# A change to a kernel

A Trainium2 kernel in raw Bass. Each change is traced through the code before it is run; then its result is given, and at the end why.

## The inputs

The reference program's inputs, by name, type and shape:

~~~text
L0_attn_x: float32 [2, 1024, 128]
L0_attn_Wq: float32 [128, 128]
L0_attn_bq: float32 [128]
L0_attn_Wk: float32 [128, 1024]
L0_attn_bk: float32 [1024]
L0_attn_Wv: float32 [128, 1024]
L0_attn_bv: float32 [1024]
L0_attn_Wo: float32 [1024, 128]
L0_attn_bo: float32 [128]
L0_attn_Wc: float32 [8, 64]
L0_ffn_group_centroids: float32 [8, 128]
L0_ffn_expert_centroids: float32 [32, 128]
L0_ffn_bias: float32 [32]
L0_ffn_wg: float32 [32, 128, 256]
L0_ffn_wu: float32 [32, 128, 256]
L0_ffn_wd: float32 [32, 256, 128]
L0_ffn_sg: float32 [128, 256]
L0_ffn_su: float32 [128, 256]
L0_ffn_sd: float32 [256, 128]
~~~

## The kernel

This version passes the check below. Parts that the changes do not touch are left out, as marked.

~~~python
from contextlib import ExitStack
import concourse.bass as bass
from concourse import mybir
F32 = mybir.dt.float32
F32R = mybir.dt.float32r
BF16 = mybir.dt.bfloat16
U32 = mybir.dt.uint32
I32 = mybir.dt.int32
ALU = mybir.AluOpType
ACT = mybir.ActivationFunctionType
AX = mybir.AxisListType
P = 128
B, T, D = 2, 1024, 128
NT = B * T // P
HT = T // P
E, G, K = 32, 8, 4
EG = E // G
KG = G // 2
HID = 256
HC = HID // P
CAP = int(B * T / E * K * 1.25)
PAIR = 2 * CAP
PT = PAIR // P
NPAIR = E // 2
SLOTS = E * CAP
SKIP = 2 * SLOTS
DX = D + 8
X_TOK, X_EXP = D, D + 1
RES = K * B * T
LAYER = 2 * RES
NH, LAT, HD = 16, 64, 8
HG = 4
NG = NH // HG
RW = 32
R0 = 2
VW = LAT + 1
SCALE = 1.0 / 8.0
NEG = -1.0e30
C_ID, C_TRI, C_CS, C_I8, C_I32 = 0, 128, 256, 512, 520
C_SQ, C_LQ, C_SK, C_LK, C_S2, C_L2, C_EPS, C_ONE = 552, 553, 554, 555, 556, 557, 558, 560
C_TOK, C_EID, C_K, C_N = 688, 704, 709, 713
ROWS = [(i, c, min(512, (i + 1) * P) if c == 0 else (i - 3) * P) for i in range(HT) for c in range(1 + i // 4)]
NS = 2 * len(ROWS)
CHUNKS = [(j, j * P, 512 - j * P, 0) for j in range(4)] + \
         [(j, max(512, j * P), 1024 - max(512, j * P), 1) for j in range(8)]
NC = len(CHUNKS)
# ... lines 47 to 60 stand in the diff
    x_t = x.rearrange("b (n p) d -> p (b n) d", p=P)
    out_t = out.rearrange("b (n p) d -> p (b n) d", p=P)
    with ExitStack() as ctx:
        def sb(name, shape, dt=F32):
            return ctx.enter_context(nc.sbuf_tensor(name, shape, dt))
        def sem(name):
            return ctx.enter_context(nc.semaphore(name))
        PS = ctx.enter_context(nc.psum_tensor("PS", [P, 8, 512], F32))
        def flat(b0, n):
            return PS[:, b0:b0 + n, :].rearrange("p b n -> p (b n)")
        cst = sb("cst", [P, C_N])
        identb = sb("identb", [P, P], BF16)
        trib = sb("trib", [P, P], BF16)
        onesb = sb("onesb", [P, P], BF16)
        causS = sb("causS", [P, P], BF16)
        xs = sb("xs", [P, NT, D])
        xn = sb("xn", [P, NT, DX])
        xnT = sb("xnT", [P, NT * P])
        cen = sb("cen", [G + E, D])
        cenn = sb("cenn", [G + E, D])
        cenT = sb("cenT", [P, G + E])
        csq = sb("csq", [G + E, 4])
        ebb = sb("ebb", [P, E])
# ... lines 84 to 89 left out
        rn = sb("rn", [P, HT])
        gs = sb("gs", [P, HT, G])
        es = sb("es", [P, HT, E])
        v8 = sb("v8", [P, HT, 8])
        i8 = sb("i8", [P, HT, 8], U32)
        idf = sb("idf", [P, HT, K])
        eif = sb("eif", [P, HT, K])
        gm = sb("gm", [P, HT, G])
        pen = sb("pen", [P, HT, G])
        mk = sb("mk", [P, HT, E])
        sel = sb("sel", [P, NT, E], BF16)
        gd = sb("gd", [P, 2, HT, K])
        ge = sb("ge", [P, 2, HT, K])
        gsum = sb("gsum", [P, HT])
        pos = sb("pos", [P, HT * K])
        over = sb("over", [P, HT * K])
        keep = sb("keep", [P, HT * K])
        slf = sb("slf", [P, HT * K])
        gate = sb("gate", [P, 2, HT * K])
        sidx = sb("sidx", [P, 2, HT * K], I32)
# ... lines 110 to 171 left out
        oh, pc, geq = parts(yg[:].rearrange("p t k d -> p (t k d)"), 0, *[(HT * K * E, "p (n e) -> p n e", dict(e=E))] * 2,
                            (HT * KG * G, "p (n e) -> p n e", dict(e=G)))
# ... lines 174 to 194 left out
        xnT_ready = sem("xnT_ready")
        sc_ready = sem("sc_ready")
        sc_read = sem("sc_read")
        sel_ready = sem("sel_ready")
        gd_ready = sem("gd_ready")
        ge_ready = sem("ge_ready")
        cum_ready = sem("cum_ready")
        slot_ready = sem("slot_ready")
# ... lines 203 to 250 left out
        ident = cst[:, C_ID:C_ID + P]
# ... lines 252 to 254 left out
        def _(sp):
            sp.dma_start(cst[:], consts).then_inc(s_const, 16)
            for h in range(4):
                sp.dma_start(xs[:, 4 * h:4 * h + 4, :], x_t[:, 4 * h:4 * h + 4, :]).then_inc(s_x, 16)
            sp.dma_start(cen[0:G, :], gcen).then_inc(s_cen, 16)
            sp.dma_start(cen[G:G + E, :], ecen).then_inc(s_cen, 16)
            sp.dma_start(ebb[:], ebias.partition_broadcast(P)).then_inc(s_cen, 16)
# ... lines 262 to 325 left out
                sp.wait_ge(s_fill, 64)
                sp.wait_ge(s_filly, 32)
                for h in range(HG):
                    sp.dma_start(Kz[Gi % 2][RW * h:RW * h + RW, h, :].bitcast(F32),
                                 Kn[RW * h:RW * h + RW, :].bitcast(F32)).then_inc(kz_ready, 16)
            sp.wait_ge(wo_x, 2 * HT)
            expert_pairs(1)
            for q, (t0, t1) in enumerate(LAST):
                for t in range(2 * q, 2 * q + 2):
                    results(1, 0, t)
                sp.dma_start(yh[:, t0:t1], ybuf[(HT + t0) * P * K:(HT + t1) * P * K]
                             .rearrange("(t p k) d -> p t k d", k=K, p=P)).then_inc(gath_h[q], 16)
            for t in (0, 1, 2, 3, 8, 9, 10, 11, 4, 5, 6, 7, 12, 13, 14, 15):
                if HT <= t < HT + LAST_PE:
                    sp.wait_ge(last_x, t - HT + 1)
                else:
                    sp.wait_ge(comb, NT + 1 + (t if t < HT else t - LAST_PE))
                sp.dma_start(out_t[:, t, :], xs[:, t, :]).then_inc(s_out, 16)
            sp.wait_ge(s_out, 16 * NT)
        @block.gpsimd
        def _(pool):
# ... lines 347 to 360 stand in the diff
            def heads(Gi, zero):
                for n in range(SLOT):
                    N = SLOT * Gi + n
                    if n % NC in DIAG:
                        pool.wait_ge(exp_done, N + 1)
                        block_ = pT[:, N % 4, 0:P]
                        nc.gpsimd.affine_select(out=block_, in_=block_, pattern=[[1, P]], compare_op=ALU.is_ge, fill=zero,
                                                base=0, channel_multiplier=-1).then_inc(mask_done, 1)
                    elif Gi in G_SCAT:
                        tk = (Gi - G_SCAT[0]) * HG * (NC - len(DIAG)) + n // NC * (NC - len(DIAG)) + n % NC - DIAG[3] - 1
                        scatter_one(1, 0, tk // K, tk % K)
            def results(L):
                pool.wait_ge(s_filly, 32)
                if L:
                    pool.wait_ge(comb, NT)
                with pool.Fori(0, NPAIR // 2) as it:
                    for j in range(2):
                        for a, tiles in enumerate(((0, 1), (2, 3, 4))):
                            pool.wait_ge(y_sb, it * 4 + (2 * NPAIR * L + 2 * j + a + 3))
                            pool.sem_inc(y_begun, 1)
                            for t in tiles:
# ... lines 382 to 390 left out
            scatter(1, 1, 0, HT)
            results(1)
        @block.scalar
        def _(act):
            act.wait_ge(s_const, 16)
            act.wait_ge(s_cen, 48)
            nc.scalar.activation(cenn[:], cen[:], ACT.Square, accum_out=csq[:, 0:1]).then_inc(s_act, 1)
            act.wait_ge(s_act, 1)
            nc.scalar.activation(csq[:, 1:2], csq[:, 0:1], ACT.Sqrt).then_inc(s_cn, 1)
            n_tables = [0]
            def load_table(function):
                nc.scalar.activation(table[:, n_tables[0]:n_tables[0] + 1], cst[0:1, C_ONE:C_ONE + 1], function)
                n_tables[0] += 1
            def ln_std_dev(r):
                load_table(ACT.Sqrt)
                act.wait_ge(ln_stat, r + 1)
                nc.scalar.activation(std[:], mv[:, :, 1], ACT.Sqrt, bias=cst[:, C_EPS:C_EPS + 1])
                nc.scalar.activation(dev[:], mv[:, :, 1], ACT.Sqrt, scale=float(D)).then_inc(ln_std, 1)
            def ln_scaled(r, H):
                for q in range(2):
                    act.wait_ge(xnT_ps, 2 * r + q + 1)
# ... lines 412 to 420 stand in the diff
                    for c in range(HC):
                        n = 8 * L + 2 * q + c
                        act.wait_ge(sh_gu, n + 1)
                        if n >= 4:
                            act.wait_ge(sh_h, n - 3)
                        nc.scalar.activation(sil[q % 2][:, c, :], PS[:, 2 + c, :], ACT.Silu).then_inc(sh_sil, 1)
            def experts(L):
                turned(L, 0, 0)
                with act.Fori(0, NPAIR // 2 - 1) as it:
                    for j in range(2):
                        pair(L, it, j)
                for j in range(2):
                    pair(L, NPAIR // 2 - 1, j)
            def turned(L, it, j):
                act.wait_ge(xeT_ps, it * 2 + (NPAIR * L + j + 1))
                nc.scalar.activation(xeT[j][:], flat(0, 2)[:, 0:PAIR], ACT.Copy).then_inc(xeT_sb, 1)
            def pair(L, it, j):
                for a in range(2):
                    for c in range(HC):
                        act.wait_ge(gu_ready, it * 8 + (4 * NPAIR * L + 4 * j + 2 * a + c + 1))
                        act.wait_ge(h_ready, it * 8 + (4 * NPAIR * L + 4 * j + 2 * a + c + 1))
                        nc.scalar.activation(sil[a][:, c, 0:CAP], PS[:, 2 + c, 0:CAP], ACT.Silu).then_inc(sil_ready, 1)
                if not (isinstance(it, int) and j):
                    turned(L, it + j, 1 - j)
            def q_round(Gi):
# ... lines 446 to 448 left out
                nc.scalar.activation(Qn[:], flat(0, 2), ACT.Identity, scale=cst[:, C_SQ:C_SQ + 1]).then_inc(tq_ready, 1)
            def k_round(Gi):
# ... lines 451 to 453 left out
                nc.scalar.activation(Kn[:], flat(2, 2), ACT.Identity, scale=cst[:, C_SK:C_SK + 1]).then_inc(tq_ready, 1)
# ... lines 455 to 465 left out
            def heads(Gi):
                if Gi == G_LN1:
                    ln_std_dev(3)
                for n in range(SLOT):
                    N = SLOT * Gi + n
                    if n == AT_QK + 1 and Gi + 1 < B * NG:
                        q_round(Gi + 1)
                    if n == AT_QK + 2 and Gi + 1 < B * NG:
                        k_round(Gi + 1)
                    if n == AT_TR + 1 and Gi == G_LN1:
                        ln_scaled(3, 1)
                    if n == AT_CNT and Gi == G_ROUTE:
                        gates(2)
# ... lines 479 to 482 left out
                    nc.scalar.activation(pT[:, N % 4, 0:w], PS[:, 4 + N % 2, 0:w], ACT.Exp).then_inc(exp_done, 1)
# ... lines 484 to 486 left out
                    act.wait_ge(yt_ps, n + 1)
                    if n >= 2:
                        act.wait_ge(wo_ps, n - 1)
                    nc.scalar.activation(yT[i % 2][:, 0:512], PS[:, 2 * (i % 2), :], ACT.Copy).then_inc(yt_a, 1)
            for H in range(2):
                ln_std_dev(H)
                ln_scaled(H, H)
                gates(H)
            shared(0)
            experts(0)
            ln_std_dev(2)
            ln_scaled(2, 0)
            for b in range(B):
                if b == 0:
                    q_round(0)
                    k_round(0)
                    load_table(ACT.Exp)
                values(b)
                for g in range(NG):
                    heads(NG * b + g)
                out_rows(b)
# ... lines 508 to 513 stand in the diff
                if t < LAST_PE:
                    if t in dict(LAST):
                        act.wait_ge(gath_h[[t0 for t0, t1 in LAST].index(t)], 16)
                    for k in range(K):
                        ins = nc.scalar.activation(yh[:, t, k, :], yh[:, t, k, :], ACT.Copy,
                                                   scale=gate[:, 1, t * K + k:t * K + k + 1])
                    ins.then_inc(term, 1)
                if t:
                    act.wait_ge(total, t)
                    nc.scalar.activation(xs[:, HT + t - 1, :], PS[:, (t - 1) % 4, 0:D], ACT.Copy).then_inc(last_x, 1)
        @block.vector
        def _(dve):
            n_dve = [0]
            def link(ins):
                n_dve[0] += 1
                ins.then_inc(s_dve, 1)
                dve.wait_ge(s_dve, n_dve[0])
            tt, ts, stt = nc.vector.tensor_tensor, nc.vector.tensor_scalar, nc.vector.scalar_tensor_tensor
            nc.vector.memset(wcT[:], 0.0).then_inc(s_zero, 1)
            nc.vector.memset(M[:], 0.0)
            nc.vector.memset(mxp[:], -3.0e38)
            nc.vector.memset(wqx[:], 0.0)
            nc.vector.memset(wkx[:], 0.0)
            nc.vector.memset(bqf[:], 0.0)
            link(nc.vector.memset(bkf[:], 0.0))
            nc.vector.memset(bkf[:, :, 0:R0], 1.0)
            nc.vector.memset(ones2[:].bitcast(F32), 1.0)
            nc.vector.memset(xn[:, :, D:DX], 0.0)
            nc.vector.memset(st[:], 0.0)
            nc.vector.memset(mv[:], 0.0).then_inc(h_ready, 2)
            nc.vector.memset(rn[:], 0.0).then_inc(y_sb, 2)
            nc.vector.memset(rec[:], 0.0).then_inc(y_ps, 2)
            nc.vector.memset(gsum[:], 0.0)
# ... lines 547 to 549 left out
            nc.vector.tensor_copy(trib[:], cst[:, C_TRI:C_TRI + P])
            nc.vector.tensor_copy(onesb[:], cst[:, C_ONE:C_ONE + P])
            link(nc.vector.tensor_copy(causS[:], cst[:, C_CS:C_CS + P]))
            nc.vector.memset(rstd[:], 0.0).then_inc(s_cst, 1)
            dve.wait_ge(s_cn, 1)
            link(ts(csq[:, 2:3], csq[:, 1:2], 1e-12, None, ALU.max))
            link(nc.vector.reciprocal(csq[:, 3:4], csq[:, 2:3]))
            ts(cenn[:], cen[:], csq[:, 3:4], None, ALU.mult).then_inc(s_cnn, 1)
            dve.wait_ge(s_ct, 1)
            nc.vector.tensor_copy(cenT[:], PS[:, 6, 0:G + E]).then_inc(s_ctc, 1)
            def fold():
                dve.wait_ge(s_w, N_W)
                dve.wait_ge(s_wk, 1)
                for r in range(3):
                    c = slice(R0 + HD * r, R0 + HD * r + HD)
                    ts(wqx[:, :, c], wq_in[:], SCALE, None, ALU.mult)
                    ts(bqf[:, :, c], bq2[:], SCALE, None, ALU.mult)
                    nc.vector.tensor_copy(wkx[:, :, c], PS[:, 6, 0:P].rearrange("p (h d) -> p h d", d=HD))
                    link(nc.vector.tensor_copy(bkf[:, :, c], PS[0:2, 7, 0:P].rearrange("p (h d) -> p h d", d=HD)))
                nc.vector.tensor_copy(brow[:], PS[0:1, 7, P:2 * P])
                for src, dst in ((bqf, bqx), (bkf, bkx)):
                    f = src[:].rearrange("p h r -> p (h r)")
                    link(ts(bqs[:].bitcast(F32R), f, cst[0:2, C_S2:C_S2 + 1], None, ALU.mult))
                    link(stt(dst[:], f, cst[0:2, C_L2:C_L2 + 1], bqs[:], ALU.mult, ALU.add))
                nc.vector.memset(rstd[:], 0.0).then_inc(s_ax, 1)
            def ln(r, H):
                t0 = H * HT
                if r != 5:
                    for t in range(HT):
                        ins = nc.vector.bn_stats(st[:, t, :], xs[:, t0 + t, :])
                    link(ins)
                for t in range(HT):
                    ins = nc.vector.bn_aggr(mv[:, t, :], st[:, t, :])
                ins.then_inc(ln_stat, 1)
                dve.wait_ge(ln_std, r + 1)
                link(nc.vector.reciprocal(rstd[:], std[:]))
                link(tt(rn[:], dev[:], rstd[:], ALU.mult))
                link(ts(rn[:], rn[:], 1e-12, None, ALU.max))
                nc.vector.reciprocal(rn[:], rn[:])
                if r >= 2:
                    dve.wait_ge(scat, 64 * 16)
# ... lines 591 to 654 stand in the diff
                        n = 8 * L + 2 * q + c
                        dve.wait_ge(sh_sil, n + 1)
                        if n >= 4:
                            dve.wait_ge(sh_y, (n - 4) // 2 + 1)
                        tt(hb[q % 2][:, c, :], sil[q % 2][:, c, :], PS[:, 4 + c, :], ALU.mult).then_inc(sh_h, 1)
                    if q:
                        shared_x(L, q - 1)
                shared_x(L, 3)
            def shared_x(L, q):
                dve.wait_ge(sh_y, 4 * L + q + 1)
                xq = xs[:, 4 * q:4 * q + 4, :].rearrange("p t d -> p (t d)")
                stt(xq, PS[:, 6 + q % 2, :], 0.5, xq, ALU.mult, ALU.add).then_inc(sh_x, 1)
            def result_rows(L, it, j):
                def step(i):
                    return it * 8 + (4 * NPAIR * L + 4 * j + i)
                dve.wait_ge(x_in[j], it * 16 + (16 * NPAIR // 2 * L + 16))
                tt(hit[:], xe[j][:, :, X_EXP:X_EXP + K], eid[:].unsqueeze(2).broadcast_to([P, PT, K]), ALU.is_equal)\
                    .then_inc(idx_step, 1)
                dve.wait_ge(idx_step, step(1))
                ts(eid[:], eid[:], 2.0, None, ALU.add)
                tt(hit[:], hit[:], cst[:, C_K:C_K + K].unsqueeze(1).broadcast_to([P, PT, K]), ALU.mult).then_inc(idx_step, 1)
                dve.wait_ge(idx_step, step(2))
                nc.vector.tensor_reduce(kth[:], hit[:], AX.X, ALU.add).then_inc(idx_step, 1)
                dve.wait_ge(idx_step, step(3))
                if L or not isinstance(it, int) or it:
                    dve.wait_ge(y_out[j], it * (16 * PT) + 16 * PT * NPAIR // 2 * L)
                stt(yidx[:, j, :], kth[:], float(LAYER * (L + 1)), xe[j][:, :, X_TOK], ALU.add, ALU.subtract)\
                    .then_inc(idx_step, 1)
                dve.wait_ge(idx_step, step(4))
            def experts(L):
                link(nc.vector.tensor_copy(eid[:], cst[:, C_EID:C_EID + PT]))
# ... lines 686 to 688 left out
            def two_pairs(L, it):
                for j in range(2):
                    result_rows(L, it, j)
                    for a in range(2):
                        for c in range(HC):
# ... lines 694 to 696 left out
                            tt(hb[a][:, c, 0:CAP], sil[a][:, c, 0:CAP], PS[:, 4 + c, 0:CAP], ALU.mult)\
# ... lines 698 to 707 left out
            def combine(L, H):
                for t0 in range(0, HT, 4):
                    combine_tiles(H, yg, range(t0, t0 + 4), lambda t: dve.wait_ge(gath[t], 16 * (2 * L + H + 1)))
                dve.wait_ge(comb, HT * (2 * L + H + 1))
            def combine_tiles(H, y, tiles, wait_results):
                n, first = len(tiles), n_dve[0] + 1
                for k in range(K):
                    for i, t in enumerate(tiles):
# ... lines 716 to 720 left out
                        ins = stt(xt, y[:, t, k, :], gate[:, H, t * K + k:t * K + k + 1], xt, ALU.mult, ALU.add)
# ... lines 722 to 726 left out
            def qk_parts(Gi):
                for q, (dst, col) in enumerate(((Qn, C_LQ), (Kn, C_LK))):
                    dve.wait_ge(tq_ready, 2 * Gi + q + 1)
                    stt(dst[:], flat(2 * q, 2), cst[:, col:col + 1], dst[:].bitcast(F32), ALU.mult, ALU.add)\
                        .then_inc(qk_split, 1)
            def row_max(Gi, s):
# ... lines 733 to 735 left out
                nc.vector.tensor_reduce(mxp[:, i, c, 2 * hp:2 * hp + 2], PS[:, 2 * hp:2 * hp + 2, 0:w], AX.X, ALU.max)\
                    .then_inc(smax, 1)
            def max_parts(Gi):
                dve.wait_ge(smax, NS * Gi + NS)
                link(tt(mxm[:], mxp[:, :, 0, :], mxp[:, :, 1, :], ALU.max))
                if Gi:
                    dve.wait_ge(mt_ready, Gi)
                link(ts(M[:, :, :, 0].bitcast(F32R), mxm[:], -1.0, None, ALU.mult))
                stt(M[:, :, :, 1].bitcast(F32R), mxm[:], -1.0, M[:, :, :, 0], ALU.mult, ALU.subtract)\
                    .then_inc(m_ready, 1)
            def q_with_max(Gi):
                dve.wait_ge(mt_ready, Gi + 1)
                tt(Qc[Gi % 2][:], flat(0, 2), Qn[:].bitcast(F32), ALU.add).then_inc(qc_ready, 1)
            def normalise(Gi, hh, half):
                X = HG * Gi + hh
                dve.wait_ge(pv_done, SLOT * Gi + NC * hh + (4 if half == 0 else NC))
                o = PS[:, 6 + half, :].rearrange("p (t l) -> p t l", l=P)
                link(nc.vector.reciprocal(rec[:, half], o[:, :, LAT:VW]))
                h = (Gi % NG) * HG + hh
                tt(os_[:, 4 * half:4 * half + 4, h * LAT:(h + 1) * LAT], o[:, :, 0:LAT],
                   rec[:, half].broadcast_to([P, 4, LAT]), ALU.mult).then_inc(norm_done, 1)
            def value_ones(b):
                if b:
                    dve.wait_ge(wo_ps, HT)
                nc.vector.memset(area_v[:, HT * NH * VW:], 0.0)
                nc.vector.memset(vs[:, :, :, LAT:VW], 1.0).then_inc(v_ones, 1)
            def heads(Gi):
                if Gi == G_LN1:
                    ln(3, 1)
                for n in range(SLOT):
                    if n % NC == 7:
                        normalise(Gi, n // NC, 0)
                    if n % NC == 3 and n > NC:
                        normalise(Gi, n // NC - 1, 1)
                    if Gi + 1 < B * NG:
                        if n == AT_SPLIT:
                            qk_parts(Gi + 1)
                        if AT_S0 <= n < AT_MAX:
                            row_max(Gi + 1, n - AT_S0)
                        if n == AT_MAX:
                            max_parts(Gi + 1)
                        if n == AT_QC:
                            q_with_max(Gi + 1)
# ... lines 779 to 785 stand in the diff
                    n = HT * b + i
                    dve.wait_ge(yt_ps, n + 1)
                    if n >= 2:
                        dve.wait_ge(wo_ps, n - 1)
                    nc.vector.tensor_copy(yT[i % 2][:, 512:1024], PS[:, 2 * (i % 2) + 1, :]).then_inc(yt_d, 1)
                    if i:
                        add_x(b, i - 1)
                    if b and i > 1:
                        stats(i - 2)
                add_x(b, HT - 1)
                dve.wait_ge(wo_x, HT * (b + 1))
                if b:
                    stats(HT - 2)
                    link(stats(HT - 1))
            def stats(i):
                dve.wait_ge(wo_x, HT + i + 1)
                return nc.vector.bn_stats(st[:, i, :], xs[:, HT + i, :])
            def add_x(b, i):
                dve.wait_ge(wo_ps, HT * b + i + 1)
                xt = xs[:, HT * b + i, :]
                tt(xt, PS[:, 6 + i % 2, 0:D], xt, ALU.add).then_inc(wo_x, 1)
            route_steps = (route_scores, route_groups, route_experts, route_hot, route_slots)
            dve.wait_ge(s_x, 64)
# ... lines 809 to 815 stand in the diff
            combine(0, 0)
            ln(2, 0)
            for b in range(B):
                value_ones(b)
# ... lines 820 to 826 stand in the diff
                        row_max(0, s)
                    max_parts(0)
                    q_with_max(0)
                for g in range(NG):
# ... lines 831 to 838 stand in the diff
            combine_tiles(1, yh, range(LAST_PE, HT), lambda t: dve.wait_ge(gath_h[-1], 16))
        @block.tensor
        def _(pe):
            mm = nc.tensor.matmul
            def ln(r, H):
                for q in range(2):
                    for t in range(4):
                        tile = 4 * q + t
# ... lines 847 to 860 stand in the diff
                    if j == t0:
                        pe.wait_ge(sel_ready, f + 1)
                    a = max(j + 1, t0)
                    mm(cols(a, t1).rearrange("p (t e) -> p t e", e=E), onesb[:],
                       sel[:, j:j + 1, :].broadcast_to([P, t1 - a, E]), start=(j == 0), stop=False, skip_group_check=True)
                mm(cols(t0, t1), trib[:], sel[:, t0:t1, :].rearrange("p t e -> p (t e)"), start=False, stop=True,
                   skip_group_check=True).then_inc(cum_ready, 1)
            def shared(L):
                def down(q):
                    pe.wait_ge(sh_h, 8 * L + 2 * q + 2)
                    if q >= 2:
                        pe.wait_ge(sh_x, 4 * L + q - 1)
                    for c in range(HC):
                        for t in range(4):
                            ins = mm(PS[:, 6 + q % 2, t * D:(t + 1) * D], hb[q % 2][:, c, t * P:(t + 1) * P], sdw[:, c, :],
                                     start=(c == 0 and t == 0), stop=(c == HC - 1), skip_group_check=True)
                    ins.then_inc(sh_y, 1)
                for q in range(4):
                    for c in range(HC):
                        n = 8 * L + 2 * q + c
                        if q:
                            pe.wait_ge(sh_h, n - 1)
# ... lines 883 to 911 left out
            def gate_up(L, it, j, a):
                rhs = xeT[j][:, a * CAP:(a + 1) * CAP]
                for c in range(HC):
                    pe.wait_ge(h_ready, it * 8 + (4 * NPAIR * L + 4 * j + 2 * a + c + 1))
                    mm(PS[:, 2 + c, 0:CAP], wgt[j][:, a, c * P:(c + 1) * P], rhs, start=True, stop=True)
                    mm(PS[:, 4 + c, 0:CAP], wut[j][:, a, c * P:(c + 1) * P], rhs, start=True, stop=True)\
                        .then_inc(gu_ready, 1)
            def down(L, it, j, a):
# ... lines 920 to 922 left out
                for c in range(HC):
                    pe.wait_ge(h_ready, it * 8 + (4 * NPAIR * L + 4 * j + 2 * a + c + 3))
                    for n, (col, m, p0, t) in enumerate(tiles):
# ... lines 926 to 938 left out
            def qk(Gi):
# ... lines 940 to 942 left out
                if Gi == G_ROUTE + 1:
                    pe.wait_ge(xnT_ready, 10)
                    pe.wait_ge(sc_read, 3)
                if Gi == G_LN1 + 2:
                    pe.wait_ge(xnT_ready, 8)
                gc = slice(g * HG * RW, (g + 1) * HG * RW)
                for q, (w, bias) in enumerate(((wqx, bqx), (wkx, bkx))):
# ... lines 950 to 955 left out
            def s_rows(Gi, s):
                i, c, w = ROWS[s // 2]
                hp = s % 2
                if s == 0:
                    if Gi == G_LN1 + 1:
                        pe.wait_ge(xnT_ready, 8)
                    if Gi == G_ROUTE + 1:
                        pe.wait_ge(slot_ready, 3)
# ... lines 964 to 979 left out
            def s_cols(Gi, n):
                N = SLOT * Gi + n
                j, t0, w, _ = CHUNKS[n % NC]
                if N >= 2:
                    pe.wait_ge(exp_done, N - 1)
                mm(PS[:, 4 + N % 2, 0:w], Kz[Gi % 2][:, n // NC, j * P:(j + 1) * P], Qc[Gi % 2][:, t0:t0 + w],
                   start=True, stop=True).then_inc(st_ready, 1)
            def pv(Gi, n):
                N = SLOT * Gi + n
                j, t0, w, half = CHUNKS[n % NC]
                X = HG * Gi + n // NC
                first = n % NC == (0 if half == 0 else 4)
                if first and X:
                    pe.wait_ge(norm_done, 2 * X - 1 + half)
                if n % NC in DIAG:
                    pe.wait_ge(mask_done, len(DIAG) * X + DIAG.index(n % NC) + 1)
                else:
                    pe.wait_ge(exp_done, N + 1)
                h = (Gi % NG) * HG + n // NC
                for k in range(w // P):
                    i = t0 // P + k
                    ins = mm(PS[:, 6 + half, (i % 4) * P:(i % 4 + 1) * P], pT[:, N % 4, k * P:(k + 1) * P],
                             area_v[:, (j * NH + h) * VW:(j * NH + h) * VW + P],
                             start=(first and k == 0), stop=(i == j), skip_group_check=True)
                ins.then_inc(pv_done, 1)
            def heads(Gi):
                pe.wait_ge(qc_ready, Gi + 1)
                for n in range(SLOT):
                    s_cols(Gi, n)
                    if n >= LAG:
                        pv(Gi, n - LAG)
                    if Gi + 1 < B * NG:
                        if n == AT_QK:
                            qk(Gi + 1)
                        if AT_S0 <= n < AT_MAX:
                            s_rows(Gi + 1, n - AT_S0)
                        if n == AT_MT:
                            max_rows(Gi + 1)
                    if n == AT_TR and Gi == G_LN1:
                        pe.wait_ge(qk_split, 2 * Gi + 4)
# ... lines 1020 to 1026 stand in the diff
                pe.wait_ge(norm_done, 2 * NH * (b + 1))
                for i in range(HT):
                    n = HT * b + i
                    if i >= 2:
                        pe.wait_ge(yt_a, n - 1)
                        pe.wait_ge(yt_d, n - 1)
                    for c in range(8):
                        ins = nc.tensor.transpose(flat(2 * (i % 2), 2)[:, c * P:(c + 1) * P], os_[:, i, c * P:(c + 1) * P], ident)
                    ins.then_inc(yt_ps, 1)
                    if i:
                        out_proj(b, i - 1)
                out_proj(b, HT - 1)
                pe.wait_ge(wo_x, HT * (b + 1))
            def out_proj(b, i):
                n = HT * b + i
                pe.wait_ge(yt_a, n + 1)
                pe.wait_ge(yt_d, n + 1)
                if i >= 2:
                    pe.wait_ge(wo_x, n - 1)
                o = PS[:, 6 + i % 2, 0:D]
                mm(o, cst[0:1, C_ONE:C_ONE + P], brow[:], start=True, stop=False)
                for c in range(8):
                    ins = mm(o, yT[i % 2][:, c * P:(c + 1) * P], wo_in[:, c, :], start=False, stop=(c == 7))
                ins.then_inc(wo_ps, 1)
            pe.wait_ge(s_const, 16)
            pe.wait_ge(s_cst, 1)
            pe.wait_ge(s_cnn, 1)
# ... lines 1054 to 1067 stand in the diff
            for c in range(8):
                mm(PS[:, 6, c * 2 * HD:(c + 1) * 2 * HD], wkT[:, c * P:(c + 1) * P], wc2, start=True, stop=True)
                mm(PS[0:2, 7, c * 2 * HD:(c + 1) * 2 * HD], bk2[:, c, :], wc2, start=True, stop=True)
            mm(PS[0:1, 7, P:2 * P], cst[0:1, C_ONE:C_ONE + 1], bor[:], start=True, stop=False)
            for c in range(8):
                ins = mm(PS[0:1, 7, P:2 * P], bvc[:, c:c + 1], wo_in[:, c, :], start=False, stop=(c == 7))
            ins.then_inc(s_wk, 1)
            pe.wait_ge(s_ax, 1)
            shared(0)
            experts(0)
            ln(2, 0)
            pe.wait_ge(xnT_ready, 6)
            for b in range(B):
                if b == 0:
                    qk(0)
                for j in range(2 if b == 0 else HT):
                    if b and j == 4:
# ... lines 1085 to 1091 stand in the diff
                        s_rows(0, s)
                        if s % 3 == 1:
                            value_half(b, 2 + s // 6, s // 3 % 2)
                    value_tile(b, 6)
                    value_tile(b, 7)
                    max_rows(0)
                pe.wait_ge(v_a, HT * (b + 1))
                pe.wait_ge(v_ones, b + 1)
                for g in range(NG):
# ... lines 1101 to 1109 stand in the diff
                o = PS[:, t % 4, 0:D]
                if t >= 4:
                    pe.wait_ge(last_x, t - 3)
                mm(o, ident, xs[:, HT + t, :], start=True, stop=False)
                pe.wait_ge(term, t + 1)
                for k in range(K):
                    ins = mm(o, ident, yh[:, t, k, :], start=False, stop=(k == K - 1))
                ins.then_inc(total, 1)
_INS = ['L0_attn_x', 'L0_attn_Wq', 'L0_attn_bq', 'L0_attn_Wk', 'L0_attn_bk', 'L0_attn_Wv', 'L0_attn_bv', 'L0_attn_Wo',
        'L0_attn_bo', 'L0_attn_Wc', 'L0_ffn_group_centroids', 'L0_ffn_expert_centroids', 'L0_ffn_bias', 'L0_ffn_wg',
        'L0_ffn_wu', 'L0_ffn_wd', 'L0_ffn_sg', 'L0_ffn_su', 'L0_ffn_sd']
def shape_constants():
    import numpy as np
    c = np.zeros((P, C_N), np.float32)
    p, q = np.arange(P)[:, None], np.arange(P)[None, :]
    c[:, C_ID:C_ID + P] = p == q
    c[:, C_TRI:C_TRI + P] = p <= q
    c[:, C_CS:C_CS + P] = np.where(q > p, NEG, 0.0)
    c[:, C_I8:C_I8 + G] = np.arange(G)
    c[:, C_I32:C_I32 + E] = np.arange(E)
    r = np.arange(P) % RW
# ... lines 1131 to 1136 left out
    c[:, C_TOK:C_TOK + NT] = LAYER - K * (q[:, 0:NT] * P + p)
    c[:, C_EID:C_EID + PT] = (q[:, 0:PT] * P + p) // CAP
# ... lines 1139 to 1153 left out
def kernel(**inputs):
# ... lines 1155 to 1161 left out
    for name in _INS:
        a = _np.ascontiguousarray(laid.get(name, inputs[name]))
# ... lines 1164 to 1171 left out
~~~

## The check

Each version is built for the chip and then run in the instruction-level simulator with its race detector on. The run must end, and the outputs must be finite and agree with the reference within bounds. A version can fail by a data race, a semaphore race, a deadlock, NaN or inf, wrong values, a read of memory that it has not written, or a refusal by the build. The simulator fills memory that was never written with NaN and refuses most reads of bytes that still belong to an earlier tile.

## Change 1, to the kernel above

~~~diff
--- before.py
+++ after.py
@@ -47,14 +47,15 @@
 SLOT = HG * NC
 LAG = 3
 DIAG = [n for n, (j, t0, w, _) in enumerate(CHUNKS) if t0 == j * P]
-AT_QK, AT_SPLIT, AT_COMB, AT_TR, AT_CNT, AT_SLOTS, AT_S0 = 0, 2, 3, 11, 12, 15, 18
+AT_QK, AT_SPLIT, AT_COMB, AT_TR, AT_CNT, AT_SLOTS, AT_S0 = 0, 2, 3, 11, 7, 9, 18
 AT_MAX, AT_MT, AT_QC = AT_S0 + NS, AT_S0 + NS + 2, AT_S0 + NS + 3
 G_COMB, G_LN1, G_ROUTE = 0, 1, NG
 G_SCAT = (NG + 1, NG + 2)
 LAST = [(0, 1), (1, 3), (3, 6), (6, 8)]
 LAST_PE = 6
+ROUTES = [(0, 0, HT), (1, 0, HT), (0, 0, HT), (1, 0, HT // 2), (1, HT // 2, HT)]
 def score_bank(f):
-    return 2 if f == 2 else 6
+    return {2: 2, 4: 4}.get(f, 6)
 def program(nc, x, Wq, bq, WkT, bk, Wv, bv, Wo, bo, WcT, gcen, ecen, ebias, wg, wu, wd, sg, su, sd, consts, out):
     xbuf = nc.dram_tensor("xbuf", [SLOTS, DX], F32).ap()
     ybuf = nc.dram_tensor("ybuf", [RES, D], F32).ap()
@@ -347,14 +348,13 @@
             for k in range(2):
                 nc.gpsimd.memset(Kz[k][:].rearrange("p h t -> p (h t)").bitcast(F32), 0.0).then_inc(s_zero, 1)
             def scatter(L, H, lo, hi):
-                pool.wait_ge(slot_ready, 2 * L + H + 1)
                 pool.wait_ge(s_fill, 16 * 4)
                 for t in range(lo, hi):
                     for k in range(K):
                         scatter_one(L, H, t, k)
             def scatter_one(L, H, t, k):
-                if L and H == 0 and t == k == 0:
-                    pool.wait_ge(slot_ready, 2 * L + H + 1)
+                if k == 0 and (H, t) in [route[:2] for route in ROUTES]:
+                    pool.wait_ge(slot_ready, (2 * L + H if t == 0 else 2 * L + H + 1) + 1)
                 pool.indirect_dma_start(
                     xbuf[:, :], bass.IndirectOffsetOnAxis(ap=sidx[:, H, t * K + k:t * K + k + 1], axis=0),
                     xn[:, H * HT + t, :], None, bounds_check=SLOTS - 1, oob_is_err=False).then_inc(scat, 16)
@@ -412,9 +412,10 @@
                     nc.scalar.activation(xnT[:, H * T + 512 * q:H * T + 512 * q + 512], PS[:, q, :], ACT.Copy)\
                         .then_inc(xnT_ready, 1)
             def gates(f):
+                H, a, b = ROUTES[f]
                 load_table(ACT.Exp)
                 act.wait_ge(gd_ready, f + 1)
-                nc.scalar.activation(ge[:, f % 2], gd[:, f % 2], ACT.Exp).then_inc(ge_ready, 1)
+                nc.scalar.activation(ge[:, H, a:b], gd[:, H, a:b], ACT.Exp).then_inc(ge_ready, 1)
             def shared(L):
                 load_table(ACT.Silu)
                 for q in range(4):
@@ -508,6 +509,7 @@
             ln_std_dev(5)
             ln_scaled(5, 1)
             gates(3)
+            gates(4)
             shared(1)
             experts(1)
             for t in range(LAST_PE + 1):
@@ -591,64 +593,74 @@
                 for t in range(HT):
                     ts(xn[:, t0 + t, 0:D], xs[:, t0 + t, :], mv[:, t, 0:1], rstd[:, t:t + 1], ALU.subtract, ALU.mult)\
                         .then_inc(xn_ready, 1)
-            def route_scores(f, H):
+            def route_scores(f):
+                H, a, b = ROUTES[f]
+                n = b - a
                 bank = score_bank(f)
                 dve.wait_ge(sc_ready, f + 1)
-                sc = PS[:, bank, 0:HT * (G + E)].rearrange("p (t n) -> p t n", n=G + E)
-                link(tt(gs[:], sc[:, :, 0:G], rn[:].unsqueeze(2).broadcast_to([P, HT, G]), ALU.mult))
-                tt(es[:], sc[:, :, G:G + E], rn[:].unsqueeze(2).broadcast_to([P, HT, E]), ALU.mult).then_inc(sc_read, 1)
-            def route_groups(f, H):
+                sc = PS[:, bank, a * (G + E):b * (G + E)].rearrange("p (t n) -> p t n", n=G + E)
+                link(tt(gs[:, a:b], sc[:, :, 0:G], rn[:, a:b].unsqueeze(2).broadcast_to([P, n, G]), ALU.mult))
+                tt(es[:, a:b], sc[:, :, G:G + E], rn[:, a:b].unsqueeze(2).broadcast_to([P, n, E]), ALU.mult).then_inc(sc_read, 1)
+            def route_groups(f):
+                H, a, b = ROUTES[f]
+                n = b - a
                 dve.wait_ge(sc_read, f + 1)
-                link(tt(es[:], es[:], ebb[:].unsqueeze(1).broadcast_to([P, HT, E]), ALU.add))
-                for t in range(HT):
+                link(tt(es[:, a:b], es[:, a:b], ebb[:].unsqueeze(1).broadcast_to([P, n, E]), ALU.add))
+                for t in range(a, b):
                     ins = nc.vector.max(v8[:, t, :], gs[:, t, :])
                 link(ins)
-                for t in range(HT):
+                for t in range(a, b):
                     ins = nc.vector.max_index(i8[:, t, :], v8[:, t, :], gs[:, t, :])
                 link(ins)
-                link(nc.vector.tensor_copy(idf[:], i8[:, :, 0:KG]))
-                link(tt(geq[:], cst[:, C_I8:C_I8 + G].unsqueeze(1).broadcast_to([P, HT * KG, G]),
-                        idf[:].rearrange("p t k -> p (t k)").unsqueeze(2).broadcast_to([P, HT * KG, G]), ALU.is_equal))
-                link(nc.vector.tensor_reduce(gm[:], geq[:].rearrange("p (t k) g -> p t g k", k=KG), AX.X, ALU.add))
-                ts(pen[:], gm[:], 1.0e9, -1.0e9, ALU.mult, ALU.add)
-                gmf = gm[:].rearrange("p t g -> p (t g)").unsqueeze(2).broadcast_to([P, HT * G, EG])
-                pnf = pen[:].rearrange("p t g -> p (t g)").unsqueeze(2).broadcast_to([P, HT * G, EG])
-                mkf = mk[:].rearrange("p t (g e) -> p (t g) e", e=EG)
-                link(tt(mkf, es[:].rearrange("p t (g e) -> p (t g) e", e=EG), gmf, ALU.mult))
+                link(nc.vector.tensor_copy(idf[:, a:b], i8[:, a:b, 0:KG]))
+                link(tt(geq[:, a * KG:b * KG], cst[:, C_I8:C_I8 + G].unsqueeze(1).broadcast_to([P, n * KG, G]),
+                        idf[:, a:b].rearrange("p t k -> p (t k)").unsqueeze(2).broadcast_to([P, n * KG, G]), ALU.is_equal))
+                link(nc.vector.tensor_reduce(gm[:, a:b], geq[:, a * KG:b * KG].rearrange("p (t k) g -> p t g k", k=KG), AX.X, ALU.add))
+                ts(pen[:, a:b], gm[:, a:b], 1.0e9, -1.0e9, ALU.mult, ALU.add)
+                gmf = gm[:, a:b].rearrange("p t g -> p (t g)").unsqueeze(2).broadcast_to([P, n * G, EG])
+                pnf = pen[:, a:b].rearrange("p t g -> p (t g)").unsqueeze(2).broadcast_to([P, n * G, EG])
+                mkf = mk[:, a:b].rearrange("p t (g e) -> p (t g) e", e=EG)
+                link(tt(mkf, es[:, a:b].rearrange("p t (g e) -> p (t g) e", e=EG), gmf, ALU.mult))
                 link(tt(mkf, mkf, pnf, ALU.add))
-            def route_experts(f, H):
-                for t in range(HT):
+            def route_experts(f):
+                H, a, b = ROUTES[f]
+                n = b - a
+                for t in range(a, b):
                     ins = nc.vector.max(v8[:, t, :], mk[:, t, :])
                 link(ins)
-                tt(gd[:, H], v8[:, :, 0:K], v8[:, :, 0:1].broadcast_to([P, HT, K]), ALU.subtract).then_inc(gd_ready, 1)
-                for t in range(HT):
+                tt(gd[:, H, a:b], v8[:, a:b, 0:K], v8[:, a:b, 0:1].broadcast_to([P, n, K]), ALU.subtract).then_inc(gd_ready, 1)
+                for t in range(a, b):
                     ins = nc.vector.max_index(i8[:, t, :], v8[:, t, :], mk[:, t, :])
                 link(ins)
-                link(nc.vector.tensor_copy(eif[:], i8[:, :, 0:K]))
-            def route_hot(f, H):
-                link(tt(oh[:], cst[:, C_I32:C_I32 + E].unsqueeze(1).broadcast_to([P, HT * K, E]),
-                        eif[:].rearrange("p t k -> p (t k)").unsqueeze(2).broadcast_to([P, HT * K, E]), ALU.is_equal))
+                link(nc.vector.tensor_copy(eif[:, a:b], i8[:, a:b, 0:K]))
+            def route_hot(f):
+                H, a, b = ROUTES[f]
+                n = b - a
+                link(tt(oh[:, a * K:b * K], cst[:, C_I32:C_I32 + E].unsqueeze(1).broadcast_to([P, n * K, E]),
+                        eif[:, a:b].rearrange("p t k -> p (t k)").unsqueeze(2).broadcast_to([P, n * K, E]), ALU.is_equal))
                 with nc.allow_low_precision("zeros and ones"):
-                    nc.vector.tensor_reduce(sel[:, H * HT:H * HT + HT, :], oh[:].rearrange("p (t k) e -> p t e k", k=K),
+                    nc.vector.tensor_reduce(sel[:, H * HT + a:H * HT + b, :], oh[:, a * K:b * K].rearrange("p (t k) e -> p t e k", k=K),
                                             AX.X, ALU.add).then_inc(sel_ready, 1)
-            def route_slots(f, H):
+            def route_slots(f):
+                H, a, b = ROUTES[f]
+                n = b - a
                 dve.wait_ge(ge_ready, f + 1)
-                link(nc.vector.tensor_reduce(gsum[:], ge[:, H], AX.X, ALU.add))
-                link(nc.vector.reciprocal(gsum[:], gsum[:]))
-                tt(ge[:, H], ge[:, H], gsum[:].unsqueeze(2).broadcast_to([P, HT, K]), ALU.mult)
+                link(nc.vector.tensor_reduce(gsum[:, a:b], ge[:, H, a:b], AX.X, ALU.add))
+                link(nc.vector.reciprocal(gsum[:, a:b], gsum[:, a:b]))
+                tt(ge[:, H, a:b], ge[:, H, a:b], gsum[:, a:b].unsqueeze(2).broadcast_to([P, n, K]), ALU.mult)
                 dve.wait_ge(cum_ready, f + 1)
-                cnt = PS[:, score_bank(f) + 1, H * HT * E:(H + 1) * HT * E].rearrange("p (t e) -> p t e", e=E)
-                link(tt(pc[:].rearrange("p (t k) e -> p t k e", k=K), oh[:].rearrange("p (t k) e -> p t k e", k=K),
-                        cnt.unsqueeze(2).broadcast_to([P, HT, K, E]), ALU.mult))
-                link(nc.vector.tensor_reduce(pos[:], pc[:], AX.X, ALU.add))
-                ts(over[:], pos[:], float(CAP), float(SKIP), ALU.is_gt, ALU.mult)
-                ts(keep[:], pos[:], float(CAP), 0.5, ALU.is_le, ALU.mult)
-                link(stt(slf[:], eif[:].rearrange("p t k -> p (t k)"), float(CAP), pos[:], ALU.mult, ALU.add))
-                nc.vector.tensor_copy(xn[:, H * HT:H * HT + HT, X_EXP:X_EXP + K], eif[:])
-                ts(xn[:, H * HT:H * HT + HT, X_TOK], cst[:, C_TOK + H * HT:C_TOK + H * HT + HT],
-                   float(LAYER * (f // 2)), None, ALU.add)
-                link(tt(gate[:, H, :], ge[:, H].rearrange("p t k -> p (t k)"), keep[:], ALU.mult))
-                stt(sidx[:, H, :], slf[:], -1.0, over[:], ALU.add, ALU.add).then_inc(slot_ready, 1)
+                cnt = PS[:, score_bank(f) + 1, (H * HT + a) * E:(H * HT + b) * E].rearrange("p (t e) -> p t e", e=E)
+                link(tt(pc[:, a * K:b * K].rearrange("p (t k) e -> p t k e", k=K), oh[:, a * K:b * K].rearrange("p (t k) e -> p t k e", k=K),
+                        cnt.unsqueeze(2).broadcast_to([P, n, K, E]), ALU.mult))
+                link(nc.vector.tensor_reduce(pos[:, a * K:b * K], pc[:, a * K:b * K], AX.X, ALU.add))
+                ts(over[:, a * K:b * K], pos[:, a * K:b * K], float(CAP), float(SKIP), ALU.is_gt, ALU.mult)
+                ts(keep[:, a * K:b * K], pos[:, a * K:b * K], float(CAP), 0.5, ALU.is_le, ALU.mult)
+                link(stt(slf[:, a * K:b * K], eif[:, a:b].rearrange("p t k -> p (t k)"), float(CAP), pos[:, a * K:b * K], ALU.mult, ALU.add))
+                nc.vector.tensor_copy(xn[:, H * HT + a:H * HT + b, X_EXP:X_EXP + K], eif[:, a:b])
+                ts(xn[:, H * HT + a:H * HT + b, X_TOK], cst[:, C_TOK + H * HT + a:C_TOK + H * HT + b],
+                   float(LAYER if f >= 2 else 0), None, ALU.add)
+                link(tt(gate[:, H, a * K:b * K], ge[:, H, a:b].rearrange("p t k -> p (t k)"), keep[:, a * K:b * K], ALU.mult))
+                stt(sidx[:, H, a * K:b * K], slf[:, a * K:b * K], -1.0, over[:, a * K:b * K], ALU.add, ALU.add).then_inc(slot_ready, 1)
             def shared(L):
                 for q in range(4):
                     for c in range(HC):
@@ -779,7 +791,7 @@
                     if n == AT_COMB and Gi == G_COMB:
                         combine(0, 1)
                     if n == AT_SLOTS and Gi == G_ROUTE:
-                        route_slots(2, 0)
+                        route_slots(2)
                 normalise(Gi, HG - 1, 1)
             def out_rows(b):
                 for i in range(HT):
@@ -809,7 +821,7 @@
             for f in range(2):
                 ln(f, f)
                 for step in route_steps:
-                    step(f, f)
+                    step(f)
             fold()
             shared(0)
             experts(0)
@@ -820,7 +832,7 @@
                 if b:
                     ln(4, 0)
                     for step in route_steps[:-1]:
-                        step(2, 0)
+                        step(2)
                 if b == 0:
                     qk_parts(0)
                     for s in range(NS):
@@ -831,8 +843,9 @@
                     heads(NG * b + g)
                 out_rows(b)
             ln(5, 1)
-            for step in route_steps:
-                step(3, 1)
+            for f in (3, 4):
+                for step in route_steps:
+                    step(f)
             shared(1)
             experts(1)
             combine(1, 0)
@@ -847,14 +860,16 @@
                         pe.wait_ge(xn_ready, HT * r + tile + 1)
                         ins = nc.tensor.transpose(PS[:, q, t * P:(t + 1) * P], xn[:, H * HT + tile, 0:D], ident)
                     ins.then_inc(xnT_ps, 1)
-            def scores(f, r, H):
-                pe.wait_ge(xnT_ready, 2 * r + 2)
-                for t in range(HT):
+            def scores(f, r):
+                H, a, b = ROUTES[f]
+                pe.wait_ge(xnT_ready, 2 * r + (1 if b < HT else 2))
+                for t in range(a, b):
                     c0 = (H * HT + t) * P
                     ins = mm(PS[:, score_bank(f), t * (G + E):(t + 1) * (G + E)], xnT[:, c0:c0 + P], cenT[:], start=True, stop=True)
                 ins.then_inc(sc_ready, 1)
-            def counts(f, H):
-                t0, t1 = H * HT, H * HT + HT
+            def counts(f):
+                H, t0, t1 = ROUTES[f]
+                t0, t1 = H * HT + t0, H * HT + t1
                 def cols(a, b):
                     return PS[:, score_bank(f) + 1, a * E:b * E]
                 for j in range(t1 - 1):
@@ -1020,7 +1035,7 @@
                         ln(3, 1)
                     if n == AT_CNT and Gi == G_ROUTE:
                         pe.wait_ge(qk_split, 2 * Gi + 4)
-                        counts(2, 0)
+                        counts(2)
                 for n in range(SLOT - LAG, SLOT):
                     pv(Gi, n)
             def out_rows(b):
@@ -1054,14 +1069,14 @@
             nc.tensor.transpose(PS[:, 6, 0:G + E], cenn[:], ident[0:G + E, 0:G + E]).then_inc(s_ct, 1)
             pe.wait_ge(s_ctc, 1)
             ln(0, 0)
-            scores(0, 0, 0)
-            counts(0, 0)
+            scores(0, 0)
+            counts(0)
             pe.wait_ge(xnT_ready, 2)
             ln(1, 1)
             pe.wait_ge(sc_read, 1)
-            scores(1, 1, 1)
+            scores(1, 1)
             pe.wait_ge(slot_ready, 1)
-            counts(1, 1)
+            counts(1)
             pe.wait_ge(s_w, N_W)
             pe.wait_ge(slot_ready, 2)
             wc2 = wcT[:].rearrange("p a d -> p (a d)")
@@ -1085,7 +1100,7 @@
                         pe.wait_ge(qc_ready, NG + 1)
                         ln(4, 0)
                     if b and j == 6:
-                        scores(2, 4, 0)
+                        scores(2, 4)
                     value_tile(b, j)
                 if b == 0:
                     for s in range(NS):
@@ -1101,9 +1116,11 @@
                     heads(NG * b + g)
                 out_rows(b)
             ln(5, 1)
-            scores(3, 5, 1)
-            counts(3, 1)
-            pe.wait_ge(slot_ready, 4)
+            for f in (3, 4):
+                scores(f, 5)
+            for f in (3, 4):
+                counts(f)
+            pe.wait_ge(slot_ready, 5)
             shared(1)
             experts(1)
             for t in range(LAST_PE):
~~~

### Trace

1. The hunks in order.
   - Constants: `AT_CNT` 12→7 and `AT_SLOTS` 15→9. New `ROUTES` has five entries. `score_bank` gives 2 for f=2, 4 for f=4, otherwise 6.
   - Pool: `scatter` loses its `slot_ready` wait. `scatter_one` gains one, conditional on `k == 0` and `(H, t)`.
   - Scalar `gates(f)`: slices `ge`/`gd` by route.
   - Scalar tail: adds `gates(4)`.
   - Vector route steps: slice `gs, es, v8, i8, idf, geq, gm, pen, mk, gd, ge, eif, oh, sel, gsum, pos, over, keep, slf, gate, sidx, xn` by a:b.
   - Vector calls: `route_slots(2)`, `step(f)`, `step(2)`, and a loop over f=3,4.
   - Tensor: `scores(f, r)` and `counts(f)` take their ranges from `ROUTES`. The tail does scores 3,4, then counts 3,4, then waits `slot_ready` 5.

2. Shapes. HT = 1024/128 = 8 and NT = 16. `ROUTES[3]` = (1,0,4) and `ROUTES[4]` = (1,4,8). For f=4, `scores` writes bank 4 columns 160 to 319 (t=4..7, 40 each), and `route_scores` reads `a*(G+E):b*(G+E)` = 160:320. The pair agrees. The count slice is (8+4)*32 = 384 to 512 of bank 5, exactly inside 512 fp32. For f=3 it is 256:384 of bank 7. The last `cols` of f=4 is also 384:512.

3. Do the moved points inside `heads(NG)` stall? On the tensor engine at n=7 `counts(2)` waits `qk_split` 2*4+4 = 12, supplied by `qk_parts(5)` on the vector engine at n=2, which needs qk(5) from n=0. `counts(2)` writes bank 3, which those `qk_split` increments show to be read out. At n=9 `route_slots(2)` waits `ge_ready` 3 (scalar n=7) and `cum_ready` 3 (tensor n=7). Before that, the vector engine at n=7 does `normalise`, waiting for `pv_done` through pv index 3, issued at tensor n=6. No cycle; `s_rows` at n=18 still finds `slot_ready` 3.

4. `counts(3)`: t0=8, t1=12, j=0..10. At j=0, `start=True` covers columns of tiles 8..11, clearing bank 7 once. At j=8 the wait is `sel_ready` 4. At j=10, a=11. The `trib` matmul then adds the tiles' own rows. `counts(4)`: t0=12, j=0..14; j=8..11 read `sel` tiles written by f=3, already covered by the wait for 4 earlier on the same queue, and j=12 waits for 5. A first matmul with `start` over the full range followed by accumulation is what the Trainium skill's PSUM page asks of a group.

5. Are banks 4 and 5 free when `scores(4)` starts? Their last users are `s_cols` and the exponential read. The last `pv` waits `mask_done` for its diagonal chunk, whose mask waits `exp_done`, so the reads are over. Afterwards `shared(1)` writes banks 2..5 and is held by `pe.wait_ge(slot_ready, 5)`, which follows all f=4 reads by the vector engine. While `counts(4)` writes bank 5 the vector engine reads 6, 7 or 4, so no bank is shared in flight.

6. Does the half wait suffice? `scores(3, 5)` waits `xnT_ready` 2*5+1 = 11, meaning the q=0 copy of round 5, columns 1024 to 1535, tiles 8..11. That is what t=0..3 reads. `scores(4, 5)` waits 12. `rn` is read by `route_scores(3)` after `sc_ready` 4, which depends on `xn_ready` of tiles issued after the reciprocal of `rn`; ScalarE/VectorE queues are strict FIFO by the Trainium skill's PSUM page, and a semaphore round trip lies between.

7. The vector order is all of f=3, then f=4. `route_slots(3)` needs `ge_ready` 4 from `gates(3)` and `cum_ready` 4 from `counts(3)`, which sits behind `scores(4)` only. Closed. Slices of f=3 and f=4 are disjoint, so the indirect DMAs of tiles 8..11 may run while f=4 writes `sidx[:, 1, 16:32]` and tiles 12..15 of `xn`. `LAYER if f >= 2 else 0` equals the old `LAYER * (f // 2)` for 0..3 and gives LAYER for f=4, where the old form would have doubled it.

8. `gates(4)` adds one `load_table`, hence one more column of `table`. The width of `table` is in lines left out, so nothing is concluded from it.

9. Now the new wait of the scatter:
   `if k == 0 and (H, t) in [route[:2] for route in ROUTES]:`
   The list is (0,0), (1,0), (0,0), (1,0), (1,4). The value is `(2 * L + H if t == 0 else 2 * L + H + 1) + 1`.
   - L=0, H=0, t=0: 1. Right.
   - L=0, H=1, t=0: 2. Right.
   - L=1, H=0, t=0: 3. Right.
   - L=1, H=1, t=0: 4. Right.
   - L=1, H=1, t=4: 5. Right.
   - L=0, H=1, t=4: 0+1+1+1 = 3.
   
   The condition does not test L. In layer 0 the route (1,0,HT) is whole, and its slots are announced by `slot_ready` = 2. Which event gives 3?

10. The printed increments of `slot_ready` are the last line of `route_slots`. f=0 and f=1 give 2. The third is `route_slots(2)`, at `n == AT_SLOTS and Gi == G_ROUTE`, i.e. in `heads(4)` of b=1. The vector program before it is: f=0,1, `fold()`, `shared(0)`, `experts(0)`, `combine(0, 0)`, `ln(2, 0)`, the four groups of b=0, and so on. In `ln(2, 0)`, r=2 meets `dve.wait_ge(scat, 64 * 16)` = 1024.

11. Can `scat` reach 1024? Layer 0 has 2*8*4 = 64 scatters of 16 each. The layer-0 call is in lines left out, but `scat` is incremented in `scatter_one`, and 64 increments before layer 1 require all 16 tiles of layer 0, including (H=1, t=4). After H=0 (32 DMAs) and H=1 tiles 0..3 (16 DMAs) `scat` is 48*16 = 768. The Pool queue then waits for `slot_ready` 3 and issues nothing behind it. Layer-1 scatters cannot fill the gap: the (1,0,0,0) one itself waits for `slot_ready` 3 and the Pool queue is blocked.

12. The cycle is therefore: Pool waits for `slot_ready` 3, which is behind `ln(2, 0)` on the vector engine; `ln(2, 0)` waits for `scat` 1024, which is behind the Pool wait. The expert loads probably block even earlier, but their waits are left out and are not needed. Every schedule meets this.

13. Weighing. The new banks, slices, half waits and moved steps close. The unknown `table` width stays open. The wait for (L=0, H=1, t=4) asks for a count one too high, whose producer depends on the scatter it holds back. The forecast is a run in which Pool and the vector engine wait on each other for ever, in layer 0.

Verdict before the run: it deadlocks (chance of passing: 3 in 100).

### Result

The version deadlocked.

~~~text
DeadlockException: Deadlock detected!
simulate(): machine quiescent with 21 timeline(s) still parked — deadlock:
  core 0 I-1467: parked on SemWait { wait: SyncWait { sync_type: semaphore, id: 140, ant_name: Some("xeT_ps"), wait_mode: sem_ge_imm, wait_value: Some(1), wait_reg: None }, receive_overhead_ns: 8 }
  core 0 I-3346: parked on SemWait { wait: SyncWait { sync_type: semaphore, id: 138, ant_name: Some("x_in0"), wait_mode: sem_ge_imm, wait_value: Some(16), wait_reg: None }, receive_overhead_ns: 7 }
  core 0 I-5256: parked on SemWait { wait: SyncWait { sync_type: semaphore, id: 138, ant_name: Some("x_in0"), wait_mode: sem_ge_imm, wait_value: Some(16), wait_reg: None }, receive_overhead_ns: 29 }
[cut]
~~~

## Trying a fix

Steps 9 to 12 found it. `xeT_ps` at 1 and `x_in0` at 16 are the first expert pair's waits, earlier than `scat` 1024; the message is cut before Pool. A repair can choose routes by L, in `scatter_one`, where the wrong wait arises.

~~~diff
--- before.py
+++ after.py
@@ -354,5 +354,5 @@
                         scatter_one(L, H, t, k)
             def scatter_one(L, H, t, k):
-                if k == 0 and (H, t) in [route[:2] for route in ROUTES]:
+                if k == 0 and (H, t) in [route[:2] for route in ROUTES[2 * L:2 + 3 * L]]:
                     pool.wait_ge(slot_ready, (2 * L + H if t == 0 else 2 * L + H + 1) + 1)
                 pool.indirect_dma_start(
~~~

For L=0 the slice is `ROUTES[0:2]`, so Pool waits for 1 and 2; for L=1 it is `ROUTES[2:5]`, with waits for 3, 4 and 5. Each count has its `route_slots`, and layer 0 can bring `scat` to 1024. The left-out layer-0 calls must start each half at tile 0. The split route's banks and slices now run for the first time and could hide a second fault, but the traced waits close. Chance of passing: 88 in 100.

The patched version passed the check.

The pass confirms the cure: with routes chosen by `L`, layer 0 waits only for counts that its own two routes bring. Layer 1 keeps its split, with waits for 3, 4 and 5, so nothing of the change is given up. The forecast's point on the layer-0 calls guessed at left-out lines; the run ended, but does not show them. The patched version was not run on a chip.

## Why change 1 failed

A wait can only end if the increments that bring its count do not depend on the work that it holds back. This follows from the code's semaphore arithmetic, and the Trainium skill's page on debugging hangs lists unsatisfiable waits as a cause of hangs, so a chip would hang too (not run). Before the change, `pool.wait_ge(slot_ready, 2 * L + H + 1)` asked layer 0 for 1 and 2 only, and tile 4 had no wait.

The trace in hindsight. The forecast was right. Step 9 decided it by evaluating the wait for L=0, H=1, t=4, and steps 10 and 11 showed that its count could not come. Step 12 closes the cycle at `ln(2, 0)`; the run stopped at the earlier block that the step called probable. The printed part of the message names no Pool wait: that Pool stood at `slot_ready` 3 follows from the code, and the pass after a change to that condition alone bears it out. Step 1 is inexact where it says that `scatter_one` gains a wait: it already had one, for the first scatter of layer 1, and the hunk replaces that condition by the wider one. Step 11 rests on a left-out layer-0 scatter call, and step 12's "even earlier" on left-out waits. The pass of the patched version settles the `table` width left open in step 8 and, for the simulator only, the bank, slice and half-wait checks of steps 2 to 7.

To carry over. When one layer's work is split into more routes and a shared helper chooses its semaphore wait from the route table, evaluate condition and value for every layer, half and tile, and compare each with the increments that can exist by then.
